# A change to a kernel

A Trainium2 kernel in raw Bass. Each change is traced through the code before it is run; then its result is given, and at the end why.

## The inputs

From the reference program:

~~~python
kernel_name = 'mk_lm_tower_d1_tok_ids2048_r4_6b1248'
_drawn_inputs = setup_inputs
def setup_inputs(seed: int=0):
    np.random.seed(seed)
    _w = jnp.asarray
    def _rec_inputs():
        import jax
        import jax.numpy as jnp
        _rk = jax.random.key(seed)
        x = jax.random.randint(jax.random.fold_in(_rk, 1), (4, 1024), 0, 168, jnp.int32)
        return x
    x = _rec_inputs()
    def _L0_tok_setup():
        import jax, jax.numpy as jnp
        import numpy as np
        NUM_SLOTS = 168
        NUM_CATS = 512
        BATCH, SEQ = (128, 200)
        key = jax.random.key(seed)
        k1, k2 = jax.random.split(key)
        inputs_hour = jax.random.randint(k1, (BATCH, SEQ), 0, NUM_SLOTS)
        catid_time_matrix = jax.random.normal(k2, (NUM_SLOTS, NUM_CATS), dtype=jnp.float32)
        return {'inputs_hour': inputs_hour, 'catid_time_matrix': catid_time_matrix}
    _L0_tok_all = _L0_tok_setup()
    _L0_tok_in = {k: v for k, v in _L0_tok_all.items() if k in ('catid_time_matrix',)}
    del _L0_tok_all
    def _L0_attn_setup():
        import jax, jax.numpy as jnp
        import numpy as np
        import math
        NUM_HEADS = 16
        key = jax.random.key(seed)
        ks = jax.random.split(key, 5)
        B, S, D = (2, 512, 512)
        scale = 1.0 / math.sqrt(D)
        return {'x': jax.random.normal(ks[0], (B, S, D), dtype=jnp.float32), 'Wq': jax.random.normal(ks[1], (D, D), dtype=jnp.float32) * scale, 'Wk': jax.random.normal(ks[2], (D, D), dtype=jnp.float32) * scale, 'Wv': jax.random.normal(ks[3], (D, D), dtype=jnp.float32) * scale, 'Wp': jax.random.normal(ks[4], (D, D), dtype=jnp.float32) * scale}
    _L0_attn_all = _L0_attn_setup()
    _L0_attn_in = {k: v for k, v in _L0_attn_all.items() if k in ('Wq', 'Wk', 'Wv', 'Wp')}
    del _L0_attn_all
    def _L0_ffn_setup():
        import jax, jax.numpy as jnp
        import numpy as np
        B, S, D_IN, D_OUT = (4, 512, 512, 512)
        EPS = 1e-10
        key = jax.random.key(seed)
        kx, kw, kb = jax.random.split(key, 3)
        x = jax.random.normal(kx, (B, S, D_IN), dtype=jnp.float32)
        weight = jax.random.normal(kw, (D_OUT, D_IN), dtype=jnp.float32) * 0.02
        bias = jax.random.normal(kb, (D_OUT,), dtype=jnp.float32) * 0.02
        return {'x': x, 'weight': weight, 'bias': bias}
    _L0_ffn_all = _L0_ffn_setup()
    _L0_ffn_in = {k: v for k, v in _L0_ffn_all.items() if k in ('weight', 'bias')}
    del _L0_ffn_all
    return {'x': x, 'L0_tok_catid_time_matrix': _L0_tok_in['catid_time_matrix'], 'L0_attn_Wq': _L0_attn_in['Wq'], 'L0_attn_Wk': _L0_attn_in['Wk'], 'L0_attn_Wv': _L0_attn_in['Wv'], 'L0_attn_Wp': _L0_attn_in['Wp'], 'L0_ffn_weight': _L0_ffn_in['weight'], 'L0_ffn_bias': _L0_ffn_in['bias']}
def setup_inputs(seed=0):
    import zlib
    import numpy as np
    out = dict(_drawn_inputs(seed))
    spreads = {}
    factors = {}
    for name, (base, spread) in spreads.items():
        noise = np.random.default_rng([zlib.crc32(name.encode()), seed]).standard_normal(out[name].shape)
        drawn = base * np.exp(spread * noise) if base else spread * noise
        out[name] = jnp.asarray(drawn.astype(out[name].dtype))
    for name, factor in factors.items():
        out[name] = (out[name] * factor).astype(out[name].dtype)
    return out
~~~

## The kernel

This version passes the check below. Parts that the changes do not touch are left out, as marked.

~~~python
from contextlib import ExitStack
import concourse.bass as bass
from concourse import mybir
ALU = mybir.AluOpType
ACT = mybir.ActivationFunctionType
AX = mybir.AxisListType
F32 = mybir.dt.float32
F16 = mybir.dt.float16
BF16 = mybir.dt.bfloat16
I32 = mybir.dt.int32
U32 = mybir.dt.uint32
ABSMAX = bass.bass_isa.ReduceOp.absmax
RADD = bass.bass_isa.ReduceOp.add
P = 128
LN_EPS = 1e-5
QUANT_EPS = 1e-10
NEG = -1e30
EXPONENT = 0x7F800000
X_SCALE = 1024.0
def lm_tower_kernel(nc, ids, table, wq_t, wk_t, wv_t, wp_t, wf_t, bias, out, probs_dram):
    B, S = ids.shape
    T, D = table.shape
    H = 16
    HD = D // H
    TB = T - P
    NT = B * S // P
    TPB = S // P
    PAIRS = NT // 2
    KC = D // P
    HG = 3
    NG = -(-H // HG)
    SLOTS = 2 * NG
    GU = H // 2
    heads = [list(range(HG * g, min(HG * g + HG, H))) for g in range(NG)]
    HB0 = HG * (NG // 2)
    V1 = HD + 1
    LT, LA = 2, 3
    O_AT, H_AT, N_AT, XT_AT, Y_AT, OUT_AT = LA + 5, LA + 7, LA + 9, LA + 10, LA + 11, LA + 13
    INV_SQRT = float(HD) ** -0.5
    ctx = ExitStack()
    with ctx:
        def sb(name, shape, dt):
            return ctx.enter_context(nc.sbuf_tensor(name, shape, dt))
        def sem(name):
            return ctx.enter_context(nc.semaphore(name))
        def pb(name):
            return ctx.enter_context(nc.psum_tensor(name, [P, 512], F32))
# ... lines 48 to 58 left out
        ident = sb("ident", [P, P], F32)
# ... lines 60 to 80 left out
        down = sb("down", [P, 2], F32)
        downs = sb("downs", [P, 2], F32)
        qs = sb("qs", [P, 2, D], F32)
        qstack = sb("qstack", [P, 2, H, 4, HD], F16)
        ks = sb("ks", [P, KC, T], F32)
        khi = sb("khi", [P, KC, T], F16)
        klo = sb("klo", [P, KC, T], F16)
# ... lines 88 to 90 left out
        v_rest = sb("v_rest", [HG * TB, NG, HG * V1], F32)
# ... lines 92 to 100 left out
        count = sb("count", [P, NT, T], F32)
        mask = sb("mask", [P, NT, T], BF16)
        NW, NWT = 3, 3
        q4 = sb("q4", [P, H, 2 * P], F16)
        gm = sb("gm", [P, 4, HG], F32)
        count_now = sb("count_now", [P, 2, T], F32)
        W = sb("W", [P, NW, HG, T], F32)
        WC = sb("WC", [P, NW, HG * T], F32)
        WT = sb("WT", [P, NWT, 4, P], F32)
# ... lines 110 to 124 left out
        sc = [pb("sc0"), pb("sc1")]
        ring = [pb("ring0"), pb("ring1")]
        av = [pb("av0"), pb("av1")]
# ... lines 128 to 131 left out
        s_probs, s_pdram, s_st0, s_var0, s_rstd0, s_lnt = (sem(n) for n in ("probs_set", "probs_stored", "st0_set", "var0_set", "rstd0_set", "lnt_set"))
        s_lntt_ps, s_lntt, s_q_ps, s_k_ps, s_v_ps = (sem(n) for n in ("lntT_psum", "lntT_set", "q_psum", "k_psum", "v_psum"))
        s_amax, s_gmax, s_kmax, s_up, s_down = (sem(n) for n in ("amax_set", "gmax_set", "kmax_set", "up_set", "down_set"))
        s_qs, s_qhi, s_qlo, s_qst = (sem(n) for n in ("qs_set", "qhi_set", "qlo_set", "qstack_set"))
        s_ks, s_khi, s_klo, s_kst = (sem(n) for n in ("ks_set", "khi_set", "klo_set", "kstack_in"))
        s_va, s_vb, s_vrest = (sem(n) for n in ("va_set", "vb_set", "vrest_in"))
        s_wps, s_wphi, s_wplo = (sem(n) for n in ("wps_set", "wphi_set", "wplo_set"))
        s_wabs, s_wsum, s_thr, s_wneg, s_wtern = (sem(n) for n in ("wabs_set", "wsum_set", "thr_set", "wneg_set", "wtern_set"))
        s_ohrow, s_ohcol, s_ohsum, s_cnt_ps, s_cnt, s_mask = (sem(n) for n in ("ohrow_set", "ohcol_set", "ohsum_set", "count_psum", "count_set", "mask_set"))
        s_ring_in, s_ring_out = sem("ring_filled"), sem("ring_evacuated")
        s_score, s_gm, s_sub, s_e, s_w = (sem(n) for n in ("scores_ready", "max_ready", "shifted", "exp_ready", "weighted"))
        s_av, s_now = sem("attended"), sem("count_now_set")
        s_rden, s_o, s_ot, s_ohi, s_olo = (sem(n) for n in ("rden_set", "o_ready", "oT_psum", "ohi_ready", "olo_ready"))
        s_h, s_h2, s_st, s_mv, s_vs, s_rstd, s_h2b = (sem(n) for n in ("h_psum", "h2_ready", "stats_ready", "meanvar_ready", "varscaled", "rstd_ready", "h2b_ready"))
# ... lines 146 to 150 left out
        def known(p):
            return p.__class__ is int
        def group_behind(p, j, lag):
            back = (j - lag) // SLOTS
            q, jj = p + back, (j - lag) % SLOTS
            if known(p) and not 0 <= q < PAIRS:
                return None
            return q, jj
        def tile_behind(p, j, at):
            if (j - at) % NG:
                return None
            d = (j - at) // NG
            q, s = p + d // 2, d % 2
            if known(p) and not 0 <= q < PAIRS:
                return None
            return q, s
        def gkey(p, j, more=0):
            return p * SLOTS + (j + more)
        def nkey(p, s, more=0):
            return p * 2 + (s + more)
        def wait(eng, s, value):
            if not known(value) or value > 0:
                eng.wait_ge(s, value)
        def units_after(j):
            g = j - NG
            if g < 0:
                return []
            done = min(HG * (g + 1), H) // 2
            return list(range(min(HG * g, H) // 2, done))
        uses = []
        for j in range(SLOTS):
            uses.append(("t", j))
            uses += [("g", u) for u in units_after(j)]
        PER_PAIR = len(uses)
        def ring_index(p, kind, i):
            if known(p) and p < 0:
                return i
            at = uses.index((kind, i))
            if known(p) and p >= PAIRS - 1:
                lost = (GU if p == PAIRS else 0) + sum(k == "g" for k, _ in uses[:at]) * (p == PAIRS - 1)
                return GU - LT + PER_PAIR * p + at - lost
            return p * PER_PAIR + (GU - LT + at)
        def ring_bank(kind, i):
            return (GU - LT + uses.index((kind, i))) % 2
        def ring_of_group(p, j):
            return ring_index(p + (j + LT) // SLOTS, "t", (j + LT) % SLOTS)
        def ring_of_unit(p, u):
            return ring_index(p - 1, "g", u)
        assert PER_PAIR % 2 == 0 and (GU - LT) % 2 == 0
        def bank_at(p, kind, i):
            if known(p):
                return ring[ring_index(p, kind, i) % 2]
            return ring[ring_bank(kind, i)]
        block = ctx.enter_context(nc.Block())
        @block.sync
        def _(sp):
            sp.dma_start(tbl[:, 0, :], table[0:P, :]).then_inc(s_tbl, 16)
# ... lines 208 to 226 left out
            for a in range(HG):
                n = len(range(a, H, HG))
                sp.dma_start(v_rest[TB * a:TB * a + TB, 0:n, V1 * a:V1 * a + V1], v_b[:, a::HG, :]).then_inc(s_vrest, 16)
            def stores(p):
                for j in range(SLOTS):
                    if (t := tile_behind(p, j, OUT_AT)) is not None:
                        q, s = t
                        sp.wait_ge(s_out, nkey(q, s, 1))
                        sp.dma_start(out_rows[bass.ds(q * (2 * P) + s * P, P), :], y[:, s, :]).then_inc(s_store[s], 16)
            stores(0)
            with sp.Fori(1, PAIRS - 1) as p:
                stores(p)
            stores(PAIRS - 1)
            stores(PAIRS)
            for s in range(2):
                sp.wait_ge(s_store[s], 16 * PAIRS)
        @block.gpsimd
        def _(pool):
# ... lines 245 to 267 left out
            def fetch_ids(q, s):
                nc.gpsimd.tensor_copy(prow_id[:, s:s + 1], ids_col[:, bass.ds(q * 2 + s, 1)]).then_inc(s_pid, 1)
# ... lines 270 to 285 left out
            pool.wait_ge(s_bias, 16)
            def body(p):
                for j in range(SLOTS):
                    if (t := group_behind(p, j, 1)) is not None:
                        q, jj = t
                        s, n = jj // NG, len(heads[jj % NG])
                        if jj % NG == 0:
                            wait(pool, s_w, gkey(q, jj, -NG) * 2)
                            nc.gpsimd.tensor_copy(count_now[:, s:s + 1, :],
                                                  count[:, bass.ds(q * 2 + s, 1), :]).then_inc(s_now, 1)
                            pool.wait_ge(s_now, nkey(q, s, 1))
                        pool.wait_ge(s_e, gkey(q, jj, 1))
                        if not known(q) or gkey(q, jj) >= NW:
                            pool.wait_ge(s_ring_in, ring_of_group(q + (jj - NW) // SLOTS, (jj - NW) % SLOTS) + 1)
                        c = count_now[:, s:s + 1, :]
                        w = W[:, jj % NW, 0:n, :]
                        wide = WC[:, jj % NW, 0:n * P].rearrange("p (a t) -> p a t", a=n)
                        rest = WC[:, jj % NW, HG * P:HG * P + n * TB].rearrange("p (a t) -> p a t", a=n)
                        nc.gpsimd.tensor_tensor(wide, w[:, :, 0:P], c[:, :, 0:P].to_broadcast([P, n, P]), ALU.mult).then_inc(s_w, 1)
                        nc.gpsimd.tensor_tensor(rest, w[:, :, P:T], c[:, :, P:T].to_broadcast([P, n, TB]), ALU.mult).then_inc(s_w, 1)
                    if (t := tile_behind(p, j, N_AT)) is not None:
                        q, s = t
                        more = not known(q) or q < PAIRS - 1
                        if more:
                            pool.wait_ge(s_h2, nkey(q, s, 1))
                            fetch_ids(q + 1, s)
                        pool.wait_ge(s_vs, nkey(q, s, 1))
                        wait(pool, s_xn, nkey(q, s, -1))
                        nc.gpsimd.tensor_tensor(rstd[:, s:s + 1], vs[:, s:s + 1], neg_half[:, 0:1],
                                                ALU.pow).then_inc(s_rstd, 1)
                        wait(pool, s_out, nkey(q, s, -1))
                        if more:
                            pool.wait_ge(s_pid, nkey(q, s, 3))
                        nc.gpsimd.tensor_tensor(h2b[:, s, :], h2[:, s, :], bias_b[:], ALU.add).then_inc(s_h2b, 1)
                        if more:
                            fetch(s)
            body(0)
            body(1)
            with pool.Fori(2, PAIRS - 1) as p:
                body(p)
            body(PAIRS - 1)
            body(PAIRS)
        @block.scalar
        def _(act):
            act.dma_start(ids_row[:], ids_flat.rearrange("(a n) -> a n", a=1).to_broadcast([P, B * S])).then_inc(s_ids_row, 16)
            act.dma_start(wq[:], wq_t.rearrange("(c p) n -> p c n", p=P)).then_inc(s_wq, 16)
# ... lines 332 to 340 left out
            for c in range(TPB):
# ... lines 342 to 347 left out
                if c == 0:
                    act.wait_ge(s_zero, 3)
                    for kc, n in ((0, P), (1, TB)):
                        act.wait_ge(s_qs, kc + 1)
                        src = qs[0:n, kc, :].rearrange("p (h d) -> p h d", h=H)
                        nc.scalar.copy(qstack[0:n, kc, :, 0, :], src).then_inc(s_qhi, 1)
                        nc.scalar.copy(qstack[0:n, kc, :, 2, :], src).then_inc(s_qst, 1)
                    act.wait_ge(s_ks, 2)
                    nc.scalar.copy(khi[:], ks[:]).then_inc(s_khi, 1)
            def evacuate_gather(u, bank):
                nc.scalar.copy(q4[:, 2 * u:2 * u + 2, :],
                               bank[:].rearrange("p (h i) -> p h i", h=2)).then_inc(s_ring_out, 1)
            for u in range(GU):
                act.wait_ge(s_ring_in, u + 1)
                evacuate_gather(u, ring[u % 2])
# ... lines 363 to 365 left out
            def body(p):
                for j in range(SLOTS):
                    if (t := group_behind(p, j, LT)) is not None:
                        q, jj = t
                        act.wait_ge(s_ring_in, ring_index(p, "t", j) + 1)
                        wait(act, s_av, gkey(q, jj, 1 - NWT))
                        bank = bank_at(p, "t", j)
                        if len(heads[jj % NG]) == HG:
                            nc.scalar.copy(WT[:, jj % NWT, 0:3, :],
                                           bank[:, 0:3 * P].rearrange("p (a i) -> p a i", a=3))
                            nc.scalar.copy(WT[0:HG * TB, jj % NWT, 3, :], bank[0:HG * TB, 3 * P:4 * P]).then_inc(s_ring_out, 1)
                        else:
                            nc.scalar.copy(WT[:, jj % NWT, 0, :], bank[:, 0:P])
                            nc.scalar.copy(WT[0:TB, jj % NWT, 3, :], bank[0:TB, 3 * P:4 * P]).then_inc(s_ring_out, 1)
                    if not known(p) or p < PAIRS - 1:
                        for u in units_after(j):
                            act.wait_ge(s_ring_in, ring_index(p, "g", u) + 1)
                            evacuate_gather(u, bank_at(p, "g", u))
                    if (t := tile_behind(p, j, O_AT + 1)) is not None:
                        q, s = t
                        act.wait_ge(s_ot, nkey(q, s, 1))
                        wait(act, s_h, nkey(q, s, -1))
                        nc.scalar.copy(o_hi[:, s], tl[s][:].rearrange("p (c i) -> p c i", c=KC)).then_inc(s_ohi, 1)
                    if (t := tile_behind(p, j, XT_AT)) is not None:
                        q, s = t
                        act.wait_ge(s_xt, nkey(q, s, 1))
                        wait(act, s_y, nkey(q, s, -1))
                        nc.scalar.copy(x_hi[:, s], tl[s][:].rearrange("p (c i) -> p c i", c=KC)).then_inc(s_xhi, 1)
                    if (t := group_behind(p, j, 0)) is not None:
                        n = len(heads[j % NG])
                        act.wait_ge(s_sub, gkey(p, j, 1))
                        w = W[:, j % NW, 0:n, :]
                        nc.scalar.activation(w, w, ACT.Exp, scale=down[:, 0:1]).then_inc(s_e, 1)
            body(0)
            body(1)
            with act.Fori(2, PAIRS - 1) as p:
                body(p)
            body(PAIRS - 1)
            body(PAIRS)
        @block.vector
        def _(dve):
            dve.wait_ge(s_tbl, 32)
            for c, n in ((0, P), (1, TB)):
# ... lines 409 to 479 left out
            for kc, n in ((0, P), (1, TB)):
                dve.wait_ge(s_qs, kc + 1)
                dve.wait_ge(s_qhi, kc + 1)
                nc.vector.tensor_tensor(qstack[0:n, kc, :, 1, :], qs[0:n, kc, :].rearrange("p (h d) -> p h d", h=H),
                                        qstack[0:n, kc, :, 0, :], ALU.subtract).then_inc(s_qlo, 1)
                dve.wait_ge(s_qlo, kc + 1)
                nc.vector.tensor_copy(qstack[0:n, kc, :, 3, :], qstack[0:n, kc, :, 1, :]).then_inc(s_qst, 1)
            dve.wait_ge(s_khi, 1)
            dve.wait_ge(s_ks, 2)
            nc.vector.tensor_tensor(klo[:], ks[:], khi[:], ALU.subtract).then_inc(s_klo, 1)
# ... lines 490 to 521 left out
            dve.wait_ge(s_down, 1)
            def body(p):
                for j in range(SLOTS):
                    if group_behind(p, j, 0) is not None:
                        n = len(heads[j % NG])
                        dve.wait_ge(s_score, gkey(p, j, 1))
                        bank = sc[j % 2][:, 0:n * T].rearrange("p (a t) -> p a t", a=n)
                        nc.vector.tensor_reduce(gm[:, j % 4, 0:n], bank, AX.X, ALU.max).then_inc(s_gm, 1)
                        dve.wait_ge(s_gm, gkey(p, j, 1))
                        wait(dve, s_w, gkey(p, j, 1 - NW) * 2)
                        nc.vector.tensor_tensor(W[:, j % NW, 0:n, :], bank,
                                                gm[:, j % 4, 0:n].unsqueeze(2).to_broadcast([P, n, T]),
                                                ALU.subtract).then_inc(s_sub, 1)
                    if (t := tile_behind(p, j, O_AT)) is not None:
                        q, s = t
                        dve.wait_ge(s_av, gkey(q, NG * s + NG - 1, 1))
# ... lines 538 to 544 left out
                            nc.vector.tensor_tensor(
                                o32[:, s, HD * h0:HD * h1].rearrange("p (h d) -> p h d", d=HD), a[:, :, 0:HD],
                                rden[:, s, h0:h1].unsqueeze(2).to_broadcast([P, h1 - h0, HD]), ALU.mult).then_inc(s_o, 1)
                    if (t := tile_behind(p, j, O_AT + 1)) is not None:
                        q, s = t
                        dve.wait_ge(s_ohi, nkey(q, s, 1))
                        wait(dve, s_h, nkey(q, s, -1))
# ... lines 552 to 572 left out
                        wait(dve, s_xt, nkey(q, s, -1))
                        nc.vector.tensor_scalar(xn[:, s, :], h2[:, s, :], mv[:, s, 0:1], rstd[:, s:s + 1],
                                                ALU.subtract, ALU.mult).then_inc(s_xn, 1)
                    if (t := tile_behind(p, j, Y_AT)) is not None:
                        q, s = t
                        dve.wait_ge(s_xhi, nkey(q, s, 1))
                        wait(dve, s_y, nkey(q, s, -1))
# ... lines 580 to 585 left out
                        wait(dve, s_store[s], q * 16)
                        nc.vector.scalar_tensor_tensor(out=y[:, s, :], in0=tl[s][:], scalar=thr[:, 3:4],
                                                       in1=h2b[:, s, :], op0=ALU.mult, op1=ALU.add).then_inc(s_out, 1)
            body(0)
            body(1)
            with dve.Fori(2, PAIRS - 1) as p:
                body(p)
            body(PAIRS - 1)
            body(PAIRS)
        @block.tensor
        def _(pe):
            pe.wait_ge(s_const, 10)
            pe.wait_ge(s_lnt, 2)
# ... lines 599 to 631 left out
                                              start=False, stop=True)
                    mm.then_inc(s_cnt_ps, 1)
            def gather(pair, u, bank):
                for a in range(2):
                    for kc in range(2):
                        rhs = oh_row[:, kc, bass.ds(pair * (2 * P), 2 * P)]
                        mm = nc.tensor.matmul(bank[:, a * 2 * P:(a + 1) * 2 * P],
                                              qstack[:, kc, 2 * u + a, :, :].rearrange("p r d -> p (r d)"), rhs,
                                              start=(kc == 0), stop=(kc == 1))
                mm.then_inc(s_ring_in, 1)
            pe.wait_ge(s_ohrow, 2)
            pe.wait_ge(s_qst, 4)
            pe.wait_ge(s_qhi, 2)
            pe.wait_ge(s_zero, 3)
            pe.wait_ge(s_va, 2)
# ... lines 647 to 653 left out
            def scores(p, j):
                s, g = j // NG, j % NG
                n = len(heads[g])
                pe.wait_ge(s_ring_out, ring_of_unit(p, heads[g][-1] // 2) + 1)
                wait(pe, s_sub, gkey(p, j, -1))
                m = mask[:, bass.ds(p * 2 + s, 1), :].to_broadcast([P, n, T])
                nc.tensor.matmul(sc[j % 2][:, 0:n * T], ident16[:], m, start=True, stop=False, skip_group_check=True)
                for a, h in enumerate(heads[g]):
# ... lines 662 to 664 left out
            def transposes(p, j):
                q, jj = group_behind(p, j, LT)
                n = len(heads[jj % NG])
                e = ring_index(p, "t", j)
                pe.wait_ge(s_ring_out, e - 1)
                pe.wait_ge(s_w, gkey(q, jj, 1) * 2)
                bank, w = bank_at(p, "t", j), WC[:, jj % NW, :]
                for a in range(n):
                    nc.tensor.transpose(bank[:, a * P:a * P + P], w[:, a * P:a * P + P], ident[:])
                nc.tensor.transpose(bank[0:n * TB, 3 * P:4 * P], w[:, HG * P:HG * P + n * TB], ident[:]).then_inc(s_ring_in, 1)
            def attend(q, jj):
                s, g = jj // NG, jj % NG
                n = len(heads[g])
                pe.wait_ge(s_ring_out, ring_of_group(q, jj) + 1)
                if g == 0:
                    wait(pe, s_o, nkey(q, s) * 2)
                b = 0 if heads[g][0] < HB0 else 1
                first = heads[g][0] in (0, HB0)
                for a, h in enumerate(heads[g]):
                    at = V1 * (h - HB0 * b)
                    nc.tensor.matmul(av[b][:, at:at + V1], WT[:, jj % NWT, a, :], v_a[:, h, :],
                                     start=(first and a == 0), stop=False, skip_group_check=True)
                at = V1 * (heads[g][0] - HB0 * b)
                nc.tensor.matmul(av[b][:, at:at + n * V1], WT[0:n * TB, jj % NWT, 3, :], v_rest[0:n * TB, g, 0:n * V1],
                                 start=False, stop=(g in (NG // 2 - 1, NG - 1)), skip_group_check=True).then_inc(s_av, 1)
            def turn(src, s):
                for c in range(KC):
                    mm = nc.tensor.transpose(tl[s][:, c * P:c * P + P], src[:, s, c * P:c * P + P], ident[:])
                return mm
# ... lines 694 to 699 left out
            def body(p):
                for j in range(SLOTS):
                    if group_behind(p, j, 0) is not None:
                        scores(p, j)
                    if group_behind(p, j, LT) is not None:
                        transposes(p, j)
                    if not known(p) or p < PAIRS - 1:
                        for u in units_after(j):
                            pe.wait_ge(s_ring_out, ring_index(p, "g", u) - 1)
                            gather(p + 1, u, bank_at(p, "g", u))
                    if (t := group_behind(p, j, LA)) is not None:
                        attend(*t)
                    if (t := tile_behind(p, j, O_AT + 1)) is not None:
                        q, s = t
                        pe.wait_ge(s_o, nkey(q, s) * 2 + 2)
                        wait(pe, s_out, nkey(q, s, -1))
                        turn(o32, s).then_inc(s_ot, 1)
                    if (t := tile_behind(p, j, H_AT)) is not None:
                        q, s = t
                        pe.wait_ge(s_olo, nkey(q, s, 1))
                        if known(p) and p == 0:
                            pe.wait_ge(s_wplo, 1)
                        project(s, (0, 1))
                    if (t := tile_behind(p, j, H_AT + 1)) is not None:
                        q, s = t
                        project(s, (2, 3)).then_inc(s_h, 1)
                    if (t := tile_behind(p, j, XT_AT)) is not None:
                        q, s = t
                        pe.wait_ge(s_xn, nkey(q, s, 1))
                        turn(xn, s).then_inc(s_xt, 1)
                    if (t := tile_behind(p, j, Y_AT + 1)) is not None:
                        q, s = t
                        pe.wait_ge(s_xlo, nkey(q, s, 1))
                        if known(p) and p <= 1:
                            pe.wait_ge(s_wtern, 1)
                        for c in range(KC):
                            nc.tensor.matmul(tl[s][:], x_hi[:, s, c, :], wtern[:, c, :], start=(c == 0), stop=False)
                            mm = nc.tensor.matmul(tl[s][:], x_lo[:, s, c, :], wtern[:, c, :], start=False,
                                                  stop=(c == KC - 1))
                        mm.then_inc(s_y, 1)
            body(0)
            body(1)
            with pe.Fori(2, PAIRS - 1) as p:
                body(p)
            body(PAIRS - 1)
            body(PAIRS)
def kernel(x, L0_tok_catid_time_matrix, L0_attn_Wq, L0_attn_Wk, L0_attn_Wv, L0_attn_Wp, L0_ffn_weight, L0_ffn_bias):
    import numpy as np
    import concourse.bacc as bacc
    from concourse.bass_utils import run_bass_kernel_spmd
# ... lines 750 to 760 left out
    args = [nc.dram_tensor(n, a.shape, mybir.dt.from_np(a.dtype), kind="ExternalInput").ap() for n, a in arrays.items()]
    shape = (*arrays["ids"].shape, arrays["table"].shape[1])
    out = nc.dram_tensor("out", shape, F32, kind="ExternalOutput").ap()
    scratch = nc.dram_tensor("probs_by_id", arrays["table"].shape, F32, kind="Internal").ap()
# ... lines 765 to 768 left out
~~~

## The check

Each version is built for the chip and then run in the instruction-level simulator with its race detector on. The run must end, and the outputs must be finite and agree with the reference within bounds. A version can fail by a data race, a semaphore race, a deadlock, NaN or inf, wrong values, a read of memory that it has not written, or a refusal by the build. The simulator fills memory that was never written with NaN and refuses most reads of bytes that still belong to an earlier tile.

## Change 1, to the kernel above

~~~diff
--- before.py
+++ after.py
@@ -30,12 +30,16 @@
     HG = 3
     NG = -(-H // HG)
     SLOTS = 2 * NG
-    GU = H // 2
+    UH = 4
+    GU = H // UH
     heads = [list(range(HG * g, min(HG * g + HG, H))) for g in range(NG)]
     HB0 = HG * (NG // 2)
     V1 = HD + 1
-    LT, LA = 2, 3
-    O_AT, H_AT, N_AT, XT_AT, Y_AT, OUT_AT = LA + 5, LA + 7, LA + 9, LA + 10, LA + 11, LA + 13
+    LW, LT, LA = 1, 3, 4
+    O_AT = LA + NG
+    OT_AT, H_AT, N_AT, XT_AT, XL_AT, Y_AT, OUT_AT = O_AT + 1, O_AT + 2, O_AT + 4, O_AT + 5, O_AT + 6, O_AT + 7, O_AT + 8
+    BY_DVE = (2,)
+    PEELED = 3
     INV_SQRT = float(HD) ** -0.5
     ctx = ExitStack()
     with ctx:
@@ -81,7 +85,7 @@
         down = sb("down", [P, 2], F32)
         downs = sb("downs", [P, 2], F32)
         qs = sb("qs", [P, 2, D], F32)
-        qstack = sb("qstack", [P, 2, H, 4, HD], F16)
+        qstack = sb("qstack", [P, 2, H, 2, HD], F16)
         ks = sb("ks", [P, KC, T], F32)
         khi = sb("khi", [P, KC, T], F16)
         klo = sb("klo", [P, KC, T], F16)
@@ -101,8 +105,10 @@
         count = sb("count", [P, NT, T], F32)
         mask = sb("mask", [P, NT, T], BF16)
         NW, NWT = 3, 3
+        qx = sb("qx", [P, GU, 2, 2 * P], F16)
         q4 = sb("q4", [P, H, 2 * P], F16)
         gm = sb("gm", [P, 4, HG], F32)
+        nb = sb("nb", [P, 4, HG], F32)
         count_now = sb("count_now", [P, 2, T], F32)
         W = sb("W", [P, NW, HG, T], F32)
         WC = sb("WC", [P, NW, HG * T], F32)
@@ -132,14 +138,16 @@
         s_probs, s_pdram, s_st0, s_var0, s_rstd0, s_lnt = (sem(n) for n in ("probs_set", "probs_stored", "st0_set", "var0_set", "rstd0_set", "lnt_set"))
         s_lntt_ps, s_lntt, s_q_ps, s_k_ps, s_v_ps = (sem(n) for n in ("lntT_psum", "lntT_set", "q_psum", "k_psum", "v_psum"))
         s_amax, s_gmax, s_kmax, s_up, s_down = (sem(n) for n in ("amax_set", "gmax_set", "kmax_set", "up_set", "down_set"))
-        s_qs, s_qhi, s_qlo, s_qst = (sem(n) for n in ("qs_set", "qhi_set", "qlo_set", "qstack_set"))
+        s_qs, s_qhi, s_qlo = (sem(n) for n in ("qs_set", "qhi_set", "qlo_set"))
         s_ks, s_khi, s_klo, s_kst = (sem(n) for n in ("ks_set", "khi_set", "klo_set", "kstack_in"))
         s_va, s_vb, s_vrest = (sem(n) for n in ("va_set", "vb_set", "vrest_in"))
         s_wps, s_wphi, s_wplo = (sem(n) for n in ("wps_set", "wphi_set", "wplo_set"))
         s_wabs, s_wsum, s_thr, s_wneg, s_wtern = (sem(n) for n in ("wabs_set", "wsum_set", "thr_set", "wneg_set", "wtern_set"))
         s_ohrow, s_ohcol, s_ohsum, s_cnt_ps, s_cnt, s_mask = (sem(n) for n in ("ohrow_set", "ohcol_set", "ohsum_set", "count_psum", "count_set", "mask_set"))
         s_ring_in, s_ring_out = sem("ring_filled"), sem("ring_evacuated")
-        s_score, s_gm, s_sub, s_e, s_w = (sem(n) for n in ("scores_ready", "max_ready", "shifted", "exp_ready", "weighted"))
+        s_score, s_gm, s_nb, s_e = (sem(n) for n in ("scores_ready", "max_ready", "shift_ready", "exp_ready"))
+        s_wpool, s_wdve = sem("weighted_by_pool"), sem("weighted_by_dve")
+        s_q4 = [sem(f"q4_in{u}") for u in range(GU)]
         s_av, s_now = sem("attended"), sem("count_now_set")
         s_rden, s_o, s_ot, s_ohi, s_olo = (sem(n) for n in ("rden_set", "o_ready", "oT_psum", "ohi_ready", "olo_ready"))
         s_h, s_h2, s_st, s_mv, s_vs, s_rstd, s_h2b = (sem(n) for n in ("h_psum", "h2_ready", "stats_ready", "meanvar_ready", "varscaled", "rstd_ready", "h2b_ready"))
@@ -172,11 +180,16 @@
             if not known(value) or value > 0:
                 eng.wait_ge(s, value)
         def units_after(j):
-            g = j - NG
-            if g < 0:
-                return []
-            done = min(HG * (g + 1), H) // 2
-            return list(range(min(HG * g, H) // 2, done))
+            return [u for u in range(GU) if (UH * u + UH - 1) // HG == j - NG]
+        def by_dve(jj):
+            return jj % NG in BY_DVE
+        DVE_SLOTS = [jj for jj in range(SLOTS) if by_dve(jj)]
+        POOL_SLOTS = [jj for jj in range(SLOTS) if not by_dve(jj)]
+        def wait_weighted(eng, q, jj):
+            if by_dve(jj):
+                eng.wait_ge(s_wdve, (q * len(DVE_SLOTS) + (DVE_SLOTS.index(jj) + 1)) * 2)
+            else:
+                eng.wait_ge(s_wpool, (q * len(POOL_SLOTS) + (POOL_SLOTS.index(jj) + 1)) * 2)
         uses = []
         for j in range(SLOTS):
             uses.append(("t", j))
@@ -194,13 +207,21 @@
             return (GU - LT + uses.index((kind, i))) % 2
         def ring_of_group(p, j):
             return ring_index(p + (j + LT) // SLOTS, "t", (j + LT) % SLOTS)
-        def ring_of_unit(p, u):
-            return ring_index(p - 1, "g", u)
-        assert PER_PAIR % 2 == 0 and (GU - LT) % 2 == 0
+        assert PER_PAIR % 2 == 0
         def bank_at(p, kind, i):
             if known(p):
                 return ring[ring_index(p, kind, i) % 2]
             return ring[ring_bank(kind, i)]
+        def weight(eng, ops, q, jj, c, done):
+            n = len(heads[jj % NG])
+            eng.wait_ge(s_e, gkey(q, jj, 1))
+            if not known(q) or gkey(q, jj) >= NW:
+                eng.wait_ge(s_ring_in, ring_of_group(q + (jj - NW) // SLOTS, (jj - NW) % SLOTS) + 1)
+            w = W[:, jj % NW, 0:n, :]
+            wide = WC[:, jj % NW, 0:n * P].rearrange("p (a t) -> p a t", a=n)
+            rest = WC[:, jj % NW, n * P:n * T].rearrange("p (a t) -> p a t", a=n)
+            ops.tensor_tensor(wide, w[:, :, 0:P], c[:, :, 0:P].to_broadcast([P, n, P]), ALU.mult).then_inc(done, 1)
+            ops.tensor_tensor(rest, w[:, :, P:T], c[:, :, P:T].to_broadcast([P, n, TB]), ALU.mult).then_inc(done, 1)
         block = ctx.enter_context(nc.Block())
         @block.sync
         def _(sp):
@@ -227,17 +248,30 @@
             for a in range(HG):
                 n = len(range(a, H, HG))
                 sp.dma_start(v_rest[TB * a:TB * a + TB, 0:n, V1 * a:V1 * a + V1], v_b[:, a::HG, :]).then_inc(s_vrest, 16)
-            def stores(p):
+            def spread(p, u):
+                for odd in range(2):
+                    for half in range(2):
+                        sp.dma_start(q4[64 * half:64 * half + 64, UH * u + odd:UH * u + UH:2, :],
+                                     qx[64 * odd:64 * odd + 64, u, :, :]).then_inc(s_q4[u], 16)
+            for u in range(GU):
+                sp.wait_ge(s_ring_out, u + 1)
+                spread(0, u)
+            def body(p):
                 for j in range(SLOTS):
+                    if not known(p) or p < PAIRS - 1:
+                        for u in units_after(j):
+                            sp.wait_ge(s_ring_out, ring_index(p, "g", u) + 1)
+                            spread(p, u)
                     if (t := tile_behind(p, j, OUT_AT)) is not None:
                         q, s = t
                         sp.wait_ge(s_out, nkey(q, s, 1))
                         sp.dma_start(out_rows[bass.ds(q * (2 * P) + s * P, P), :], y[:, s, :]).then_inc(s_store[s], 16)
-            stores(0)
-            with sp.Fori(1, PAIRS - 1) as p:
-                stores(p)
-            stores(PAIRS - 1)
-            stores(PAIRS)
+            for p in range(PEELED):
+                body(p)
+            with sp.Fori(PEELED, PAIRS - 1) as p:
+                body(p)
+            body(PAIRS - 1)
+            body(PAIRS)
             for s in range(2):
                 sp.wait_ge(s_store[s], 16 * PAIRS)
         @block.gpsimd
@@ -286,23 +320,11 @@
             pool.wait_ge(s_bias, 16)
             def body(p):
                 for j in range(SLOTS):
-                    if (t := group_behind(p, j, 1)) is not None:
+                    if (t := group_behind(p, j, LW)) is not None and not by_dve(j - LW):
                         q, jj = t
-                        s, n = jj // NG, len(heads[jj % NG])
                         if jj % NG == 0:
-                            wait(pool, s_w, gkey(q, jj, -NG) * 2)
-                            nc.gpsimd.tensor_copy(count_now[:, s:s + 1, :],
-                                                  count[:, bass.ds(q * 2 + s, 1), :]).then_inc(s_now, 1)
-                            pool.wait_ge(s_now, nkey(q, s, 1))
-                        pool.wait_ge(s_e, gkey(q, jj, 1))
-                        if not known(q) or gkey(q, jj) >= NW:
-                            pool.wait_ge(s_ring_in, ring_of_group(q + (jj - NW) // SLOTS, (jj - NW) % SLOTS) + 1)
-                        c = count_now[:, s:s + 1, :]
-                        w = W[:, jj % NW, 0:n, :]
-                        wide = WC[:, jj % NW, 0:n * P].rearrange("p (a t) -> p a t", a=n)
-                        rest = WC[:, jj % NW, HG * P:HG * P + n * TB].rearrange("p (a t) -> p a t", a=n)
-                        nc.gpsimd.tensor_tensor(wide, w[:, :, 0:P], c[:, :, 0:P].to_broadcast([P, n, P]), ALU.mult).then_inc(s_w, 1)
-                        nc.gpsimd.tensor_tensor(rest, w[:, :, P:T], c[:, :, P:T].to_broadcast([P, n, TB]), ALU.mult).then_inc(s_w, 1)
+                            pool.wait_ge(s_now, nkey(q, jj // NG, 1))
+                        weight(pool, nc.gpsimd, q, jj, count_now[:, jj // NG:jj // NG + 1, :], s_wpool)
                     if (t := tile_behind(p, j, N_AT)) is not None:
                         q, s = t
                         more = not known(q) or q < PAIRS - 1
@@ -319,9 +341,9 @@
                         nc.gpsimd.tensor_tensor(h2b[:, s, :], h2[:, s, :], bias_b[:], ALU.add).then_inc(s_h2b, 1)
                         if more:
                             fetch(s)
-            body(0)
-            body(1)
-            with pool.Fori(2, PAIRS - 1) as p:
+            for p in range(PEELED):
+                body(p)
+            with pool.Fori(PEELED, PAIRS - 1) as p:
                 body(p)
             body(PAIRS - 1)
             body(PAIRS)
@@ -351,12 +373,10 @@
                         act.wait_ge(s_qs, kc + 1)
                         src = qs[0:n, kc, :].rearrange("p (h d) -> p h d", h=H)
                         nc.scalar.copy(qstack[0:n, kc, :, 0, :], src).then_inc(s_qhi, 1)
-                        nc.scalar.copy(qstack[0:n, kc, :, 2, :], src).then_inc(s_qst, 1)
                     act.wait_ge(s_ks, 2)
                     nc.scalar.copy(khi[:], ks[:]).then_inc(s_khi, 1)
             def evacuate_gather(u, bank):
-                nc.scalar.copy(q4[:, 2 * u:2 * u + 2, :],
-                               bank[:].rearrange("p (h i) -> p h i", h=2)).then_inc(s_ring_out, 1)
+                nc.scalar.copy(qx[:, u, :, :], bank[:].rearrange("p (v i) -> p v i", v=2)).then_inc(s_ring_out, 1)
             for u in range(GU):
                 act.wait_ge(s_ring_in, u + 1)
                 evacuate_gather(u, ring[u % 2])
@@ -369,19 +389,15 @@
                         q, jj = t
                         act.wait_ge(s_ring_in, ring_index(p, "t", j) + 1)
                         wait(act, s_av, gkey(q, jj, 1 - NWT))
-                        bank = bank_at(p, "t", j)
-                        if len(heads[jj % NG]) == HG:
-                            nc.scalar.copy(WT[:, jj % NWT, 0:3, :],
-                                           bank[:, 0:3 * P].rearrange("p (a i) -> p a i", a=3))
-                            nc.scalar.copy(WT[0:HG * TB, jj % NWT, 3, :], bank[0:HG * TB, 3 * P:4 * P]).then_inc(s_ring_out, 1)
-                        else:
-                            nc.scalar.copy(WT[:, jj % NWT, 0, :], bank[:, 0:P])
-                            nc.scalar.copy(WT[0:TB, jj % NWT, 3, :], bank[0:TB, 3 * P:4 * P]).then_inc(s_ring_out, 1)
+                        used = (HG + 1 if len(heads[jj % NG]) == HG else 2) * P
+                        nc.scalar.copy(WT[:, jj % NWT, 0:used // P, :], bank_at(p, "t", j)[:, 0:used].rearrange(
+                            "p (a i) -> p a i", i=P)).then_inc(s_ring_out, 1)
                     if not known(p) or p < PAIRS - 1:
                         for u in units_after(j):
                             act.wait_ge(s_ring_in, ring_index(p, "g", u) + 1)
+                            act.wait_ge(s_q4[u], p * 64 + 64)
                             evacuate_gather(u, bank_at(p, "g", u))
-                    if (t := tile_behind(p, j, O_AT + 1)) is not None:
+                    if (t := tile_behind(p, j, OT_AT)) is not None:
                         q, s = t
                         act.wait_ge(s_ot, nkey(q, s, 1))
                         wait(act, s_h, nkey(q, s, -1))
@@ -391,14 +407,18 @@
                         act.wait_ge(s_xt, nkey(q, s, 1))
                         wait(act, s_y, nkey(q, s, -1))
                         nc.scalar.copy(x_hi[:, s], tl[s][:].rearrange("p (c i) -> p c i", c=KC)).then_inc(s_xhi, 1)
-                    if (t := group_behind(p, j, 0)) is not None:
+                    if group_behind(p, j, 0) is not None:
                         n = len(heads[j % NG])
-                        act.wait_ge(s_sub, gkey(p, j, 1))
-                        w = W[:, j % NW, 0:n, :]
-                        nc.scalar.activation(w, w, ACT.Exp, scale=down[:, 0:1]).then_inc(s_e, 1)
-            body(0)
-            body(1)
-            with act.Fori(2, PAIRS - 1) as p:
+                        act.wait_ge(s_nb, gkey(p, j, 1))
+                        if not known(p) or gkey(p, j) >= NW:
+                            wait_weighted(act, p + (j - NW) // SLOTS, (j - NW) % SLOTS)
+                        for a in range(n):
+                            ex = nc.scalar.activation(W[:, j % NW, a, :], sc[j % 2][:, a * T:a * T + T], ACT.Exp,
+                                                      bias=nb[:, j % 4, a:a + 1], scale=down[:, 0:1])
+                        ex.then_inc(s_e, 1)
+            for p in range(PEELED):
+                body(p)
+            with act.Fori(PEELED, PAIRS - 1) as p:
                 body(p)
             body(PAIRS - 1)
             body(PAIRS)
@@ -482,8 +502,6 @@
                 dve.wait_ge(s_qhi, kc + 1)
                 nc.vector.tensor_tensor(qstack[0:n, kc, :, 1, :], qs[0:n, kc, :].rearrange("p (h d) -> p h d", h=H),
                                         qstack[0:n, kc, :, 0, :], ALU.subtract).then_inc(s_qlo, 1)
-                dve.wait_ge(s_qlo, kc + 1)
-                nc.vector.tensor_copy(qstack[0:n, kc, :, 3, :], qstack[0:n, kc, :, 1, :]).then_inc(s_qst, 1)
             dve.wait_ge(s_khi, 1)
             dve.wait_ge(s_ks, 2)
             nc.vector.tensor_tensor(klo[:], ks[:], khi[:], ALU.subtract).then_inc(s_klo, 1)
@@ -522,16 +540,6 @@
             dve.wait_ge(s_down, 1)
             def body(p):
                 for j in range(SLOTS):
-                    if group_behind(p, j, 0) is not None:
-                        n = len(heads[j % NG])
-                        dve.wait_ge(s_score, gkey(p, j, 1))
-                        bank = sc[j % 2][:, 0:n * T].rearrange("p (a t) -> p a t", a=n)
-                        nc.vector.tensor_reduce(gm[:, j % 4, 0:n], bank, AX.X, ALU.max).then_inc(s_gm, 1)
-                        dve.wait_ge(s_gm, gkey(p, j, 1))
-                        wait(dve, s_w, gkey(p, j, 1 - NW) * 2)
-                        nc.vector.tensor_tensor(W[:, j % NW, 0:n, :], bank,
-                                                gm[:, j % 4, 0:n].unsqueeze(2).to_broadcast([P, n, T]),
-                                                ALU.subtract).then_inc(s_sub, 1)
                     if (t := tile_behind(p, j, O_AT)) is not None:
                         q, s = t
                         dve.wait_ge(s_av, gkey(q, NG * s + NG - 1, 1))
@@ -545,7 +553,7 @@
                             nc.vector.tensor_tensor(
                                 o32[:, s, HD * h0:HD * h1].rearrange("p (h d) -> p h d", d=HD), a[:, :, 0:HD],
                                 rden[:, s, h0:h1].unsqueeze(2).to_broadcast([P, h1 - h0, HD]), ALU.mult).then_inc(s_o, 1)
-                    if (t := tile_behind(p, j, O_AT + 1)) is not None:
+                    if (t := tile_behind(p, j, OT_AT)) is not None:
                         q, s = t
                         dve.wait_ge(s_ohi, nkey(q, s, 1))
                         wait(dve, s_h, nkey(q, s, -1))
@@ -573,7 +581,7 @@
                         wait(dve, s_xt, nkey(q, s, -1))
                         nc.vector.tensor_scalar(xn[:, s, :], h2[:, s, :], mv[:, s, 0:1], rstd[:, s:s + 1],
                                                 ALU.subtract, ALU.mult).then_inc(s_xn, 1)
-                    if (t := tile_behind(p, j, Y_AT)) is not None:
+                    if (t := tile_behind(p, j, XL_AT)) is not None:
                         q, s = t
                         dve.wait_ge(s_xhi, nkey(q, s, 1))
                         wait(dve, s_y, nkey(q, s, -1))
@@ -586,9 +594,27 @@
                         wait(dve, s_store[s], q * 16)
                         nc.vector.scalar_tensor_tensor(out=y[:, s, :], in0=tl[s][:], scalar=thr[:, 3:4],
                                                        in1=h2b[:, s, :], op0=ALU.mult, op1=ALU.add).then_inc(s_out, 1)
-            body(0)
-            body(1)
-            with dve.Fori(2, PAIRS - 1) as p:
+                    if group_behind(p, j, 0) is not None:
+                        n = len(heads[j % NG])
+                        dve.wait_ge(s_score, gkey(p, j, 1))
+                        nc.vector.tensor_reduce(gm[:, j % 4, 0:n], sc[j % 2][:, 0:n * T].rearrange("p (a t) -> p a t", a=n),
+                                                AX.X, ALU.max, negate=True).then_inc(s_gm, 1)
+                        dve.wait_ge(s_gm, gkey(p, j, 1))
+                        wait(dve, s_e, gkey(p, j, -3))
+                        nc.vector.tensor_scalar(nb[:, j % 4, 0:n], gm[:, j % 4, 0:n], down[:, 0:1], None,
+                                                ALU.mult).then_inc(s_nb, 1)
+                    if j % NG == 0 and group_behind(p, j, 0) is not None:
+                        if not known(p) or p > 0:
+                            q, jj = p - 1, j + NG - 1
+                            wait_weighted(dve, q, jj)
+                        nc.vector.tensor_copy(count_now[:, j // NG:j // NG + 1, :],
+                                              count[:, bass.ds(p * 2 + j // NG, 1), :]).then_inc(s_now, 1)
+                    if (t := group_behind(p, j, LW)) is not None and by_dve(j - LW):
+                        q, jj = t
+                        weight(dve, nc.vector, q, jj, count[:, bass.ds(q * 2 + jj // NG, 1), :], s_wdve)
+            for p in range(PEELED):
+                body(p)
+            with dve.Fori(PEELED, PAIRS - 1) as p:
                 body(p)
             body(PAIRS - 1)
             body(PAIRS)
@@ -632,15 +658,15 @@
                                               start=False, stop=True)
                     mm.then_inc(s_cnt_ps, 1)
             def gather(pair, u, bank):
-                for a in range(2):
+                for v in range(UH // 2):
                     for kc in range(2):
                         rhs = oh_row[:, kc, bass.ds(pair * (2 * P), 2 * P)]
-                        mm = nc.tensor.matmul(bank[:, a * 2 * P:(a + 1) * 2 * P],
-                                              qstack[:, kc, 2 * u + a, :, :].rearrange("p r d -> p (r d)"), rhs,
-                                              start=(kc == 0), stop=(kc == 1))
+                        mm = nc.tensor.matmul(bank[:, v * 2 * P:(v + 1) * 2 * P],
+                                              qstack[:, kc, UH * u + 2 * v:UH * u + 2 * v + 2, :, :].rearrange(
+                                                  "p h r d -> p (h r d)"), rhs, start=(kc == 0), stop=(kc == 1))
                 mm.then_inc(s_ring_in, 1)
             pe.wait_ge(s_ohrow, 2)
-            pe.wait_ge(s_qst, 4)
+            pe.wait_ge(s_qlo, 2)
             pe.wait_ge(s_qhi, 2)
             pe.wait_ge(s_zero, 3)
             pe.wait_ge(s_va, 2)
@@ -654,8 +680,9 @@
             def scores(p, j):
                 s, g = j // NG, j % NG
                 n = len(heads[g])
-                pe.wait_ge(s_ring_out, ring_of_unit(p, heads[g][-1] // 2) + 1)
-                wait(pe, s_sub, gkey(p, j, -1))
+                for u in sorted({heads[g][0] // UH, heads[g][-1] // UH}):
+                    pe.wait_ge(s_q4[u], p * 64 + 64)
+                wait(pe, s_e, gkey(p, j, -1))
                 m = mask[:, bass.ds(p * 2 + s, 1), :].to_broadcast([P, n, T])
                 nc.tensor.matmul(sc[j % 2][:, 0:n * T], ident16[:], m, start=True, stop=False, skip_group_check=True)
                 for a, h in enumerate(heads[g]):
@@ -667,11 +694,11 @@
                 n = len(heads[jj % NG])
                 e = ring_index(p, "t", j)
                 pe.wait_ge(s_ring_out, e - 1)
-                pe.wait_ge(s_w, gkey(q, jj, 1) * 2)
+                wait_weighted(pe, q, jj)
                 bank, w = bank_at(p, "t", j), WC[:, jj % NW, :]
                 for a in range(n):
                     nc.tensor.transpose(bank[:, a * P:a * P + P], w[:, a * P:a * P + P], ident[:])
-                nc.tensor.transpose(bank[0:n * TB, 3 * P:4 * P], w[:, HG * P:HG * P + n * TB], ident[:]).then_inc(s_ring_in, 1)
+                nc.tensor.transpose(bank[0:n * TB, n * P:n * P + P], w[:, n * P:n * T], ident[:]).then_inc(s_ring_in, 1)
             def attend(q, jj):
                 s, g = jj // NG, jj % NG
                 n = len(heads[g])
@@ -685,7 +712,7 @@
                     nc.tensor.matmul(av[b][:, at:at + V1], WT[:, jj % NWT, a, :], v_a[:, h, :],
                                      start=(first and a == 0), stop=False, skip_group_check=True)
                 at = V1 * (heads[g][0] - HB0 * b)
-                nc.tensor.matmul(av[b][:, at:at + n * V1], WT[0:n * TB, jj % NWT, 3, :], v_rest[0:n * TB, g, 0:n * V1],
+                nc.tensor.matmul(av[b][:, at:at + n * V1], WT[0:n * TB, jj % NWT, n, :], v_rest[0:n * TB, g, 0:n * V1],
                                  start=False, stop=(g in (NG // 2 - 1, NG - 1)), skip_group_check=True).then_inc(s_av, 1)
             def turn(src, s):
                 for c in range(KC):
@@ -709,7 +736,7 @@
                             gather(p + 1, u, bank_at(p, "g", u))
                     if (t := group_behind(p, j, LA)) is not None:
                         attend(*t)
-                    if (t := tile_behind(p, j, O_AT + 1)) is not None:
+                    if (t := tile_behind(p, j, OT_AT)) is not None:
                         q, s = t
                         pe.wait_ge(s_o, nkey(q, s) * 2 + 2)
                         wait(pe, s_out, nkey(q, s, -1))
@@ -717,7 +744,7 @@
                     if (t := tile_behind(p, j, H_AT)) is not None:
                         q, s = t
                         pe.wait_ge(s_olo, nkey(q, s, 1))
-                        if known(p) and p == 0:
+                        if known(q) and q == 0:
                             pe.wait_ge(s_wplo, 1)
                         project(s, (0, 1))
                     if (t := tile_behind(p, j, H_AT + 1)) is not None:
@@ -727,19 +754,19 @@
                         q, s = t
                         pe.wait_ge(s_xn, nkey(q, s, 1))
                         turn(xn, s).then_inc(s_xt, 1)
-                    if (t := tile_behind(p, j, Y_AT + 1)) is not None:
+                    if (t := tile_behind(p, j, Y_AT)) is not None:
                         q, s = t
                         pe.wait_ge(s_xlo, nkey(q, s, 1))
-                        if known(p) and p <= 1:
+                        if known(q) and q == 0:
                             pe.wait_ge(s_wtern, 1)
                         for c in range(KC):
                             nc.tensor.matmul(tl[s][:], x_hi[:, s, c, :], wtern[:, c, :], start=(c == 0), stop=False)
                             mm = nc.tensor.matmul(tl[s][:], x_lo[:, s, c, :], wtern[:, c, :], start=False,
                                                   stop=(c == KC - 1))
                         mm.then_inc(s_y, 1)
-            body(0)
-            body(1)
-            with pe.Fori(2, PAIRS - 1) as p:
+            for p in range(PEELED):
+                body(p)
+            with pe.Fori(PEELED, PAIRS - 1) as p:
                 body(p)
             body(PAIRS - 1)
             body(PAIRS)
~~~

### Trace

1. The diff, hunk by hunk.
- Constants: `UH = 4`, `GU = H // UH` = 4, `LW, LT, LA = 1, 3, 4`, new stage offsets, `BY_DVE`, `PEELED = 3`.
- Buffers: `qstack` has 2 rows per head; `qx` and `nb` are new.
- Semaphores: `s_qst`, `s_sub`, `s_w` go; `s_nb`, `s_wpool`, `s_wdve`, `s_q4[u]` come.
- Helpers: `units_after`, `wait_weighted`, `weight`; the WC tail moves to `n * P`; `ring_of_unit` goes.
- Sync: `spread` DMAs qx into q4; `stores` becomes `body`.
- Pool: weights every group except jj 2 and 8; the count_now copy leaves.
- ACT: evacuates into qx, one WT copy, Exp straight from `sc` with bias `nb`.
- DVE: negated max, nb, the count_now copy, weights for jj 2 and 8; the score work moves to the end of the slot.
- PE: gather of 4 heads, new waits, tail transpose at `n * P`, shifted stages.
- All five engine loops: `body(0..2)`, `Fori(3, 15)`, `body(15)`, `body(16)`.

2. Numbers. ids is (4, 1024), so NT = 32 and PAIRS = 16. NG = 6, SLOTS = 12. O_AT = 10, OT_AT = 11, H_AT = 12, N_AT = 14, XT_AT = 15, XL_AT = 16, Y_AT = 17, OUT_AT = 18.

3. Ring indices. `units_after` gives u0 at j=7, u1 at 8, u2 at 9, u3 at 11. uses has 12 + 4 = 16 entries. At p=0 the first "t" is j=3 with index 1 + 3 = 4, exactly after the four opening gathers. At p=3, g0 is 48 + 1 + 8 = 57, bank 1, and `ring_bank` gives (1 + 8) % 2 = 1. At p=15 the lost term removes earlier g entries: t11 is 1 + 240 + 14 - 3 = 252. At p=16, t0 is 1 + 256 - 4 = 253. The sequence has no gap.

4. Does the q4 layout survive? The gather output partitions are (h r d): the even head's hi and lo at 0:64, the odd head's at 64:128. `spread` writes heads 4u + odd and 4u + odd + 2 into both halves, from `qx[64 * odd:64 * odd + 64, u, :, :]`, shape [64, 2, 256] on both sides. That reproduces hi, lo, hi, lo.

5. Could `spread` overwrite q4 while scores still read it? Unit 0 holds heads 0..3; the last reader is group 1 of tile 1 at j=7, issued before that slot's gather on PE. Matmuls complete in program order, as the Trainium skill's TensorE page states. The gather's `s_ring_in` releases ACT, ACT's `s_ring_out` releases the DMA. Unit 3 ends with head 15 in group 5, j=11, likewise. The next scores wait for `p * 64 + 64`, all four DMAs at 16 each.

6. qx reuse: ACT waits `s_q4[u]` >= p*64+64 before refilling qx[u]; at p=0 that is 64, the opening spread. Only one spread per unit is in flight, so the 64-step waits are met by one set of increments.

7. Scores and Exp. ACT reads `sc[j % 2]` after `s_nb`, which follows DVE's max through `s_gm`, so the two readers do not collide in the bank. PE rewrites the bank after `wait(pe, s_e, gkey(p, j, -1))`: at j=5 it needs 5 - 1 = 4 exps, groups 0..3, covering group 3 on the same bank. nb has four slots and waits `gkey(p, j, -3)`: at j=4, one exp, group 0. Bias nb is a [P, 1] SBUF operand and PSUM is a legal ScalarE input. With negated max, down*s - down*max matches the old shifted Exp.

8. W and WC reuse. ACT writes W[j % 3] after `wait_weighted` on group j-3. At j=3 that is jj=0, s_wpool 2; at j=5, jj=2, s_wdve 2; at p=3, j=0, it is q=2, jj=9: s_wpool (20 + 8) * 2 = 56. POOL_SLOTS is 0,1,3,4,5,6,7,9,10,11, where 9 has index 7, so 8 is right. WC is guarded by `s_ring_in` of the transposes three groups back.

9. count_now: at p=1, j=0, DVE waits for (0, 5), the last Pool group of tile 0; no dve group reads count_now. The Pool waits `s_now` at jj 0 and 6.

10. The WT copy reads bank partitions 120..127 of the fourth block, which the transpose of 120 rows leaves alone. Opening gathers wrote all 128 partitions of both banks, assuming their unseen loop calls `gather(0, u, ...)`; stale but written. `attend` reads only 0:n*TB. For n=1 the block is index 1, partitions 0:40, matching `n * P`.

11. Does the tail of the pipeline drain? Tile (q, s) reaches stage `at` at global slot 12q + 6s + at. The last tile is (15, 1), base 186. The last body is `body(16)`, ending at slot 203. O 196, H 198, N 200, XT 201, XL 202 and Y 203 fit. OUT is 186 + 18 = 204, the first slot of a body(17) that no engine runs.

12. Checking this with `tile_behind` itself: for p=16, j=0, d = -18 // 6 = -3, q = 16 + (-2) = 14, s = 1. For j=6, d = -2, q = 15, s = 0. Other j fail `% NG`. So (15, 1) is never returned. The old OUT_AT of 3 + 13 = 16 gave j=10, d = -1, q=15, s=1, slot 202, so it drained.

13. Consequence on the sync queue. `sp.dma_start(out_rows..., y[:, s, :])` for s=1 runs for q = 0..14, 15 times, giving s_store[1] = 240. The closing `sp.wait_ge(s_store[s], 16 * PAIRS)` asks for 256. The early peel does not add one: p=2, j=0 gives q=0, p=0 and 1 give negative q and None. Fori(3, 15) gives q=1..12, body(15) q=13, body(16) q=14. Fifteen in all. s_store[0] gets 16 stores, 256, and passes. Nothing else printed increments s_store.

14. Does something else stop it earlier? PE's OT wait `wait(pe, s_out, nkey(q, s, -1))` for (15, 1) needs 30, and outputs through (14, 1) give exactly 30; DVE issues that output at slot 192, before PE's slot 197. The av handover at slot 10 has DVE's O block first in its slot, waiting only for the slot-9 attend. No earlier cycle appears in the printed lines; the DVE lines between h2 and xn are partly left out.

15. Weighing. The handoffs through qx, q4, sc, W and WC close on printed waits. The missing drain is certain on every schedule: the last tile's output is never stored and the sync engine waits for 256 with 240 reachable. The run should end as a hang at the close, rather than reach a comparison of values.

Verdict before the run: it deadlocks (chance of passing: 3 in 100).

### Result

The version deadlocked.

~~~text
DeadlockException: Deadlock detected!
simulate(): machine quiescent with 5 timeline(s) still parked — deadlock:
  The program has branches, so an instruction said to be still to come may never run.
  Core 0: SP is stuck at I-4059 (UnconditionalBranch, just after kernel.py:268): stored1 (Sem190) is 240 and must be >= 256. Everything found on this core that adds to it has run; SP I-243 (DMACopy, kernel.py:268) is the last in program order.
  Core 0: PL is stuck at I-4073 (EventSemaphore, just after kernel.py:341): barrier_Pool_Activation_PE_DVE_SP_gather (Sem96) is 3 and must be >= 4. SP I-4070 (Drain, just after kernel.py:268) would add 1, but comes 1 instruction after I-4059, where SP is stuck.
  Core 0: ACT is stuck at I-4065 (EventSemaphore, just after kernel.py:409): barrier_Pool_Activation_PE_DVE_SP_release (Sem97) is 0 and must be >= 1. PL I-4074 (EventSemaphore) would add 4, but comes 1 instruction after I-4073, where PL is stuck.
  Core 0: PE is stuck at I-4067 (EventSemaphore, just after kernel.py:764): barrier_Pool_Activation_PE_DVE_SP_release (Sem97) is 0 and must be >= 1. PL I-4074 (EventSemaphore) would add 4, but comes 1 instruction after I-4073, where PL is stuck.
  Core 0: DVE is stuck at I-4069 (EventSemaphore, just after kernel.py:588): barrier_Pool_Activation_PE_DVE_SP_release (Sem97) is 0 and must be >= 1. PL I-4074 (EventSemaphore) would add 4, but comes 1 instruction after I-4073, where PL is stuck.
~~~

## Trying a fix

Steps 11 to 13 found it: SP's `stored1` is 240 and must be >= 256, for the missing store of tile (15, 1), set off by `OUT_AT = 18`. DVE and SP need slot 204; one more body on both supplies it without moving a stage or adding same-slot waits.

~~~diff
--- before.py
+++ after.py
@@ -273,4 +273,5 @@
             body(PAIRS - 1)
             body(PAIRS)
+            body(PAIRS + 1)
             for s in range(2):
                 sp.wait_ge(s_store[s], 16 * PAIRS)
@@ -619,4 +620,5 @@
             body(PAIRS - 1)
             body(PAIRS)
+            body(PAIRS + 1)
         @block.tensor
         def _(pe):
~~~

At p=17, j=0 `tile_behind` gives (15, 1), so SP adds the sixteenth store and `stored1` can reach 256. Every printed group test gives None there, so no score, weight or spread is repeated. DVE's output stage is partly left out and likely uses `OUT_AT`. The remaining risk is a wrong value that the hang hid; the printed layouts and handoffs close, so passing is likely. Chance of passing: 88 in 100.

The patched version passed the check.

The run confirms that the closing wait on `s_store[1]` is met and the outputs agree; the patched version was not run on a chip. It cures the fault by adding the missing store and gives up no part of the change, only adding one drain body on two engines. The guard of DVE's output stage was a guess at left-out lines, and neither hunk was tested alone. The spread is kept out of the added SP body by `p < PAIRS - 1`, not by a group test. `OUT_AT = O_AT + 7` is another place to mend, untested.

## Why change 1 failed

The rule comes from the code and the message: a semaphore wait needs its full count, so each engine's drain bodies have to reach the last tile's slot at the largest stage offset that this engine runs. Before the change `OUT_AT` was `LA + 13` with `LA` at 3, and `stores(PAIRS)` still reached the last store. A chip (not run) would hang too, since no instruction supplies the missing increments.

The trace in hindsight. The forecast was right, and steps 11 to 13 decided it. Step 10 assumed the operand of the unseen opening gather calls, and step 14's claim that the O block waits "only for the slot-9 attend" passes over left-out DVE lines. The result settles step 14's doubt about an earlier stall: the other four engines had reached the final barrier. The pass of the patched version supports the handoff checks of steps 3 to 9 in the simulator.

To carry over. When a change lengthens the stage offsets of a software pipeline, compute, for each engine, the last tile's slot at the largest offset which that engine runs and compare it with the last slot that its drain bodies cover, then count the increments against the closing wait.
